# A change to a kernel

A Trainium2 kernel in raw Bass. Each change is traced through the code before it is run; then its result is given, and at the end why.

## The inputs

From the reference program:

~~~python
kernel_name = 'mk_decoder_preln_d1_seqx_r4_e0db53'
~~~

The reference program's inputs, by name, type and shape:

~~~text
x: float32 [64, 128, 512]
ctx_2048: float32 [64, 128, 512]
L0_attn_in_proj_w: float32 [2048, 512]
L0_attn_conv_w: float32 [1024, 1, 4]
L0_attn_conv_b: float32 [1024]
L0_attn_x_proj_w: float32 [160, 1024]
L0_attn_dt_proj_w: float32 [1024, 128]
L0_attn_dt_proj_b: float32 [1024]
L0_attn_A_log: float32 [1024, 16]
L0_attn_D: float32 [1024]
L0_attn_out_proj_w: float32 [512, 1024]
L0_xattn_w_in: float32 [384, 128]
L0_xattn_b_in: float32 [384]
L0_xattn_w_out: float32 [128, 128]
L0_xattn_b_out: float32 [128]
L0_xattn_w_ct: float32 [128, 128]
L0_xattn_b_ct: float32 [128]
L0_ffn_router_w: float32 [8, 512]
L0_ffn_down_w: float32 [8, 16, 512]
L0_ffn_up_w: float32 [8, 512, 16]
~~~

## The kernel

This version passes the check below. Parts that the changes do not touch are left out, as marked.

~~~python
import concourse.bass as bass
from concourse import mybir
from contextlib import ExitStack
def decoder_layer(nc, x_d, ctx_d, w_in_d, conv_w_d, conv_b_d, w_xt_d, w_xbc_d, w_dt_d, dt_b_d, a_log_d,
                  d_skip_d, w_outp_d, w_qk_d, b_qk_d, w_v_d, b_v_d, w_o_d, w_ct_d, b_ct_d,
                  w_router_d, w_down_d, w_up_d, ident_d, ident_bf_d, ident4_d, band_d, iota_d, out_d):
    F32, BF, U32 = mybir.dt.float32, mybir.dt.bfloat16, mybir.dt.uint32
    ALU, ACT, AX = mybir.AluOpType, mybir.ActivationFunctionType, mybir.AxisListType
    P = 128
    B, T, H = x_d.shape
    GB = 2
    NG = B // GB
    NT = GB * T
    KH = H // P
    I = w_outp_d.shape[1] * P
    NI = I // P
    NQ = NI // 2
    N = a_log_d.shape[2]
# ... lines 19 to 21 left out
    NE = w_router_d.shape[2]
    EPS = 1e-5
    NBLK = H // P
    WIN = 2 * P
    NEAR = P + 32
    RS = N // 2
# ... lines 28 to 35 left out
    PS_Y, PS_B, PS_ATT = 2, 3, 4
    NSPREAD = 6
    stack = ExitStack()
    with stack:
        def sb(name, shape, dt=F32):
            return stack.enter_context(nc.sbuf_tensor(name, shape, dt))
        def sem(name):
            return stack.enter_context(nc.semaphore(name))
# ... lines 44 to 47 left out
        w_xbc = sb("w_xbc", [P, NI, 2 * N])
# ... lines 49 to 60 left out
        w_router = sb("w_router", [P, KH, NE])
# ... lines 62 to 67 left out
        iota = sb("iota", [P, NE])
        neg_half = sb("neg_half", [P, GB])
        held = sb("held", [P, 2])
# ... lines 71 to 73 left out
        xt_a = sb("xt_a", [P, KH, NT])
        hc0 = sb("hc0", [P, NI, NT])
# ... lines 76 to 88 stand in the diff
        yz = sb("yz", [P, NI, NT])
        probs_mem = sb("probs_mem", [P, 4 * 4 * WIN])
# ... lines 91 to 98 left out
        zeros = sb("zeros", [P, 2 * GB])
        ln_sum = {k: sb("ln_sum_" + k, [P, GB]) for k in "ate"}
# ... lines 101 to 107 stand in the diff
                size *= d
            v = mem[:, at:at + size]
# ... lines 110 to 117 left out
        xt_e = part(probs_mem, GB * H, KH, NT)
        act_e = part(probs_mem, 2 * GB * H, NT)
        gated = part(probs_mem, 2 * GB * H + NT, NT)
        g_rep = part(probs_mem, 2 * GB * H + 2 * NT, GB, NE, 16)
        bc_d = nc.dram_tensor("bc_rows", (RS, 4 * NT), F32, kind="Internal").ap()
        ps = stack.enter_context(nc.psum_tensor("ps", [P, 8, 512], F32))
        w_loaded = sem("w_loaded")
        x_in, xres_in, x_out, enc_in = sem("x_in"), sem("xres_in"), sem("x_out"), sem("enc_in")
        win_in = [sem(f"win_in_{k}") for k in range(2)]
        const_done, setup_done, a_exp = sem("const_done"), sem("setup_done"), sem("a_exp")
        da_reset, st_open, bo_ps, bo_done, att_zero = sem("da_reset"), sem("st_open"), sem("bo_ps"), sem("bo_done"), sem("att_zero")
        ln_stat, ln_aggr, ln_eps, ln_rstd, ln_shift, ln_out = [
            {k: sem(f"{what}_{k}") for k in "ate"} for what in ("ln_stat", "ln_aggr", "ln_eps", "ln_rstd", "ln_shift", "ln_out")]
        xt_ps = {k: sem("xt_ps_" + k) for k in "ae"}
        xt_done = {k: sem("xt_done_" + k) for k in "ae"}
        hin_ps, gin_ps, tap3_done, tap_done, conv_done, u_done, gate_done, gate_act = [
            sem(k) for k in ("hin_ps", "gin_ps", "tap3_done", "tap_done", "conv_done", "u_done", "gate_done", "gate_act")]
        ts_ps, ts_done, bc_ps, bc_made, bc_out, da_zeroed = [
            sem(k) for k in ("ts_ps", "ts_done", "bc_ps", "bc_made", "bc_out", "da_zeroed")]
        bc_in = [sem(f"bc_in_{r}") for r in range(RS)]
        dt_ps, z_done, sp_abs, sp_exp, sp_ln, sp_one, sp_c, sp_d, dt_done, du_done = [
            sem(k) for k in ("dt_ps", "z_done", "sp_abs", "sp_exp", "sp_ln", "sp_one", "sp_c", "sp_d", "dt_done", "du_done")]
        da_done, dbx_done, h_done, hcd_done, hcp_done, hc_used = [
            sem(k) for k in ("da_done", "dbx_done", "h_done", "hcd_done", "hcp_done", "hc_used")]
        skip_done, y_done, ytr_ps, yz_done, outp_ps, x1_done = [
            sem(k) for k in ("skip_done", "y_done", "ytr_ps", "yz_done", "outp_ps", "x1_done")]
        xb_done, qk_ps, qk_done, v_ps, v_done = [sem(k) for k in ("xb_done", "qk_ps", "qk_done", "v_ps", "v_done")]
        s_ps, max_done, shift_ps, q_done, st_ps, p_done, o_ps, o_done = [
# ... lines 146 to 157 stand in the diff
                    (w_o, w_o_d), (w_ct, w_ct_d), (b_ct, b_ct_d), (w_router, w_router_d),
                    (w_down, w_down_d), (w_up, w_up_d), (ident, ident_d), (ident_bf, ident_bf_d), (ident4, ident4_d),
                    (band, band_d), (iota, iota_d)]
# ... lines 161 to 168 left out
        def reached(engine, semaphore, count):
            if not (isinstance(count, int) and count <= 0):
                engine.wait_ge(semaphore, count)
        @block.sync
        def _(sp):
            for dst, src in resident:
                sp.dma_start(dst[:], src).then_inc(w_loaded, 16)
            def rows(dram, g):
                return dram[bass.ds(g * GB, GB)].rearrange("b t h -> t b h")
            def piece(slot, p):
                sp.dma_start(w_in[:, slot], w_in_d[:, p]).then_inc(win_in[slot], 16)
            def spread(j, r):
# ... lines 181 to 185 left out
                sp.dma_start(bc[:, r].rearrange("p k t -> p (k t)"), bc_d[r].partition_broadcast(P)).then_inc(bc_in[r], 16)
            def context(i):
                reached(sp, ln_aggr["e"], i)
                sp.dma_start(enc[:], ctx_d[i]).then_inc(enc_in, 16)
            def iteration(g, cur, nxt, p1, p2):
                j = g + 1
                if nxt:
                    reached(sp, xt_ps["a"], j * 2)
                    sp.dma_start(x_new[:], rows(x_d, j)).then_inc(x_in, 16)
# ... lines 195 to 201 left out
                if nxt:
                    reached(sp, gin_ps, j * NQ)
                    piece(0, 1)
                if p2:
                    sp.wait_ge(x3_done, (g - 1) * GB)
                    sp.dma_start(rows(out_d, g - 2), x_att[:]).then_inc(x_out, 16)
                if nxt:
                    sp.wait_ge(hin_ps, j * NQ + 1)
                    piece(1, 2)
                    sp.wait_ge(hin_ps, j * NQ + 2)
                    piece(0, 3)
                    sp.wait_ge(gin_ps, j * NQ + 1)
                    piece(1, 4)
                    sp.wait_ge(hin_ps, j * NQ + 3)
# ... lines 216 to 218 left out
                if nxt:
                    sp.wait_ge(gin_ps, j * NQ + 2)
                    piece(1, 6)
# ... lines 222 to 229 stand in the diff
                    reached(sp, x2_done, g * GB)
                    sp.dma_start(x_res[:], rows(x_d, g)).then_inc(xres_in, 16)
# ... lines 232 to 234 left out
            with nc.Fori(2, NG - 2, 2, engines=bass.OrderedEngineSet([sp.engine])) as g:
# ... lines 236 to 241 left out
            sp.wait_ge(x_out, NG * 16)
        @block.gpsimd
        def _(pool):
# ... lines 245 to 254 stand in the diff
                                        ALU.pow).then_inc(ln_rstd[use], n)
            def times_b(g, s):
                ic, r = s // RS, s % RS
                q = ic // 2
                if s % (2 * RS) == 0:
                    pool.wait_ge(du_done, g * NQ + q + 1)
# ... lines 261 to 263 left out
                nc.gpsimd.tensor_tensor(
                    ring[:, s % RING, :].rearrange("p (n t) -> p n t", n=2),
                    du[:, q % 2, (ic % 2) * NT:(ic % 2 + 1) * NT].rearrange("p (n t) -> p n t", n=1)
                    .to_broadcast([P, 2, NT]),
                    bc[:, r, 0:2, :], ALU.mult).then_inc(dbx_done, 1)
            def times_c(g, s):
                pool.wait_ge(h_done, H0 + 1 + g * SG + s)
                nc.gpsimd.tensor_tensor(ring[:, s % RING, :], ring[:, s % RING, :],
                                        bc[:, s % RS, 2:4, :].rearrange("p a t -> p (a t)"),
                                        ALU.mult).then_inc(hcp_done, 1)
# ... lines 274 to 404 left out
        def _(act):
            act.wait_ge(w_loaded, ALL_W)
            nc.scalar.activation(a_neg[:], a_neg[:], ACT.Exp).then_inc(a_exp, 1)
            act.wait_ge(bo_ps, 1)
            nc.scalar.copy(w_o[0:32, 0, :], ps[0:32, 0, 0:P]).then_inc(bo_done, 1)
# ... lines 410 to 416 stand in the diff
                    act.wait_ge(dt_done, g * NQ + ic // 2 + 1)
                if (s - DAR) % SG in DVE_C:
                    reached(act, hcd_done, g * NDC + dvc(s - DAR + 1) if s >= DAR else (g - 1) * NDC + dvc(s - DAR + SG + 1))
                    nc.scalar.copy(ps[:, s % DAR, :].rearrange("p (k t) -> p k t", t=T)[:, :, 0:1],
                                   zeros[:].rearrange("p (k o) -> p k o", o=1)).then_inc(da_reset, 1)
                act.wait_ge(h_done, g * SG + s + 1)
                for n in (2 * r, 2 * r + 1):
                    nc.scalar.activation(
                        ps[:, s % DAR, (n % 2) * NT:(n % 2 + 1) * NT].rearrange("p (b t) -> p b t", b=GB)[:, :, 1:T],
                        delta[:, ic, :].rearrange("p (b t) -> p b t", b=GB)[:, :, 1:T], ACT.Exp,
                        scale=a_neg[:, ic, n:n + 1]).then_inc(da_done, 1)
# ... lines 428 to 431 left out
            def squares(use, g, b):
                i = g * GB + b
                if use == "a":
                    reached(act, yz_done, (g - 1) * NI)
                    reached(act, gate_done, g * NQ)
                    if b:
                        act.wait_ge(ln_aggr["a"], i)
                src = {"a": x_new, "t": x_res, "e": x_att}[use]
                act.wait_ge({"a": ln_stat["a"], "t": x1_done, "e": x2_done}[use], i + 1)
                nc.scalar.activation({"a": ps[:, PS_B, :], "t": ps[:, PS_ATT + b, :], "e": enc[:]}[use], src[:, b, :], ACT.Square,
                                     scale=-float(H), bias=ln_sum[use][:, b:b + 1],
                                     accum_out=ln_var[use][:, b:b + 1]).then_inc(ln_aggr[use], 1)
            def variance(use, g, b):
                act.wait_ge(ln_aggr[use], g * GB + b + 1)
                nc.scalar.activation(ln_rs[use][:, b:b + 1], ln_var[use][:, b:b + 1], ACT.Identity,
                                     scale=1.0 / H ** 3, bias=eps[:]).then_inc(ln_eps[use], 1)
            def normalise(use, g, b, dst, src, done):
                act.wait_ge(ln_shift[use], g * GB + b + 1)
                nc.scalar.activation(dst, src[:, b, :], ACT.Identity, scale=ln_rs[use][:, b:b + 1],
                                     bias=ln_nm[use][:, b:b + 1]).then_inc(done, 1)
# ... lines 452 to 459 left out
            def step_size(j, q):
                reached(act, du_done, (j - 1) * NQ + q + 1)
                reached(act, da_done, ((j - 1) * SG + 2 * RS * (q + 1)) * 2)
                act.wait_ge(dt_ps, j * NQ + q + 1)
                for a in range(2):
# ... lines 465 to 488 stand in the diff
                nc.scalar.activation(skip[:, ic % 2, :], u[:, ic, :], ACT.Identity,
                                     scale=d_skip[:, ic:ic + 1]).then_inc(skip_done, 1)
            def y_back(g, ic):
                if ic == 0:
                    reached(act, outp_ps, g * GB)
                act.wait_ge(ytr_ps, g * NI + ic + 1)
                nc.scalar.copy(yz[:, ic, :], ps[:, PS_B, 0:NT]).then_inc(yz_done, 1)
            def transposed(use, count, dst, bank):
                act.wait_ge(xt_ps[use], count)
                nc.scalar.copy(dst.rearrange("p a t -> p (a t)"), ps[:, bank, :]).then_inc(xt_done[use], 1)
            def tap3(j, q):
                act.wait_ge(hin_ps, j * NQ + q + 1)
                for a in range(2):
                    ic = 2 * q + a
                    reached(act, u_done, (j - 1) * NQ + q + 1)
                    nc.scalar.activation(hc0[:, ic, :], ps[:, PS_B, a * NT:(a + 1) * NT], ACT.Identity,
                                         scale=conv_w[:, ic, KC - 1:KC], bias=conv_b[:, ic:ic + 1]).then_inc(tap3_done, 1)
            def u_silu(j, q):
                act.wait_ge(conv_done, j * NI + 2 * q + 2)
                reached(act, du_done, (j - 1) * NQ + q + 1)
                reached(act, skip_done, (j - 1) * NI + 2 * q + 2)
                nc.scalar.activation(u[:, 2 * q:2 * q + 2, :], hc0[:, 2 * q:2 * q + 2, :],
                                     ACT.Silu).then_inc(u_done, 1)
            def gate_raw(j, q):
                reached(act, y_done, (j - 1) * NI + 2 * q + 2)
                act.wait_ge(gin_ps, j * NQ + q + 1)
                nc.scalar.copy(gate_t[:, :, 2 * q * P:(2 * q + 2) * P],
                               ps[:, PS_B, :].rearrange("p (b c) -> p b c", b=GB)).then_inc(gate_done, 1)
            def gate_silu(g, h):
                act.wait_ge(gate_done, g * NQ + 2 * h + 2)
                z = gate_t[:, :, 4 * h * P:4 * (h + 1) * P]
                nc.scalar.activation(z, z, ACT.Silu).then_inc(gate_act, 1)
            def ts_copy(j):
                act.wait_ge(ts_ps, j + 1)
# ... lines 523 to 530 stand in the diff
                transposed("a", j * 2 + k + 1, xt_a[:, 2 * k:2 * k + 2, :], PS_B)
            def attention(g, p2, b, what, n=0):
                i = (g - 1) * GB + b
                if what == "qk":
                    act.wait_ge(qk_ps, i * 4 + n + 1)
                    nc.scalar.activation(qk[:, n, :], ps[:, PS_ATT + n % 2, :], ACT.Identity,
                                         scale=0.25 if n < 2 else 1.0, bias=b_qk[:, n:n + 1]).then_inc(qk_done, 1)
                elif what == "v":
                    act.wait_ge(v_ps, i + 1)
                    nc.scalar.copy(v_aug[:, :, :, 0:DH].rearrange("p k h d -> p (k h) d"),
                                   ps[:, PS_ATT, :].rearrange("p (a d) -> p a d", d=DH)).then_inc(v_done, 1)
                elif what == "exp":
                    if b == 0 and n == 0 and p2:
                        act.wait_ge(x3_done, (g - 1) * GB)
# ... lines 545 to 547 left out
                    nc.scalar.activation(probs[:, :, blk, lo:hi], ps[:, PS_ATT:PS_ATT + 4, (n % 2) * WIN + lo:(n % 2) * WIN + hi],
                                         ACT.Exp).then_inc(p_done, 1)
                elif what == "o":
                    act.wait_ge(o_ps, i * 2 + n + 1)
                    nc.scalar.copy(o_sb[:, n, :], ps[:, PS_ATT, :]).then_inc(o_done, 1)
                else:
                    act.wait_ge(rden_done, i + 1)
# ... lines 555 to 561 stand in the diff
                nc.scalar.activation(act_e, ps[:, PS_ATT + 2, 0:NT], ACT.Silu).then_inc(act_done, 1)
            def iteration(g, cur, nxt, p1, p2):
                j = g + 1
# ... lines 565 to 577 left out
                if cur:
                    decays(g, 3)
                    gate_raw(g, 3)
# ... lines 581 to 585 left out
                if nxt:
                    squares("a", g + 1, 0)
# ... lines 588 to 593 left out
                    decays(g, 7)
                if p1:
# ... lines 596 to 602 stand in the diff
                    experts_x(g - 2, 1)
                if nxt:
                    squares("a", g + 1, 1)
# ... lines 606 to 608 left out
                if p1:
                    attention_x(g - 1, 0)
                    squares("t", g - 1, 1)
# ... lines 612 to 616 left out
                    router_exp(g - 2)
                if nxt:
# ... lines 619 to 625 stand in the diff
                if nxt:
                    variance("a", g + 1, 1)
# ... lines 628 to 642 left out
                if nxt:
# ... lines 644 to 650 stand in the diff
                    x_copy(j, 0)
# ... lines 652 to 665 left out
                    attention(g, p2, 0, "exp", 0)
                    attention(g, p2, 0, "exp", 1)
                if cur:
                    decays(g, 23)
                    decays(g, 24)
                if p1:
                    attention(g, p2, 0, "exp", 2)
                    attention(g, p2, 0, "exp", 3)
                if cur:
# ... lines 675 to 697 left out
                if p1:
                    attention(g, p2, 0, "wide")
# ... lines 700 to 709 left out
                if p1:
# ... lines 711 to 718 stand in the diff
                    decays(g, 35)
# ... lines 720 to 727 left out
                if nxt:
                    gate_raw(j, 0)
# ... lines 730 to 735 left out
                if nxt:
                    u_silu(j, 0)
# ... lines 738 to 744 stand in the diff
                    skip_term(g, 6)
                if p1:
                    squares("e", g - 1, 0)
# ... lines 748 to 750 left out
                if nxt:
                    gate_raw(j, 1)
# ... lines 753 to 813 left out
                if p1:
                    attention(g, p2, 1, "wide")
                if nxt:
# ... lines 817 to 847 stand in the diff
                    skip_term(j, 1)
# ... lines 849 to 860 left out
        def _(pe):
# ... lines 862 to 866 left out
            def transposed_x(g, k, cur, p1):
                j = g + 1
                if k == 0:
                    if p1:
                        pe.wait_ge(yz_done, g * NI)
                    if cur:
                        pe.wait_ge(gate_done, (g + 1) * NQ)
# ... lines 874 to 876 left out
                transposes("a", k, x_new, PS_B)
            def experts_in(g):
                pe.wait_ge(ln_out["e"], (g + 1) * GB)
# ... lines 880 to 886 stand in the diff
                last.then_inc(gt_ps, 1)
            def transposes(use, k, xn, bank):
                for kk in (2 * k, 2 * k + 1):
                    for b in range(GB):
                        at = (kk % 2) * NT + b * T
                        last = nc.tensor.transpose(ps[:, bank, at:at + T], xn[:, b, kk * P:(kk + 1) * P], ident[:])
                last.then_inc(xt_ps[use], 1)
            def near(n):
                for hp in range(4):
                    r = 32 * hp
                    nc.tensor.matmul(ps[:, PS_ATT + hp, 0:NJ * NEAR].rearrange("p (j w) -> p j w", j=NJ),
                                     ident4[r:r + 32, :], band[r:r + 32, 0:1, 0:NEAR].to_broadcast([32, NJ, NEAR]),
                                     start=True, stop=False, skip_group_check=True)
                for a, lo, hi in {0: ((0, 0, 64), (1, 0, 32)), NBLK - 1: ((2, P, NEAR), (3, P - 32, NEAR))}.get(n, ()):
                    for hp in range(4):
                        r = 32 * hp
                        nc.tensor.matmul(ps[32 * a:32 * a + 32, PS_ATT + hp, 0:NJ * NEAR].rearrange("p (j w) -> p j w", j=NJ)[:, :, lo:hi],
                                         ident_bf[r:r + 32, r:r + 32], band[r:r + 32, 3:4, 0:hi - lo].to_broadcast([32, NJ, hi - lo]),
                                         start=False, stop=False, skip_group_check=True)
# ... lines 906 to 912 left out
            def attention(g, p2, b, what, n=0):
                i = (g - 1) * GB + b
                if what == "proj":
# ... lines 916 to 918 left out
                    for j in (2 * n, 2 * n + 1):
                        if n:
                            pe.wait_ge(qk_done, i * 4 + j - 1)
                        nc.tensor.matmul(ps[:, PS_ATT + j % 2, :], w_qk[:, j, :], xb[:], start=True, stop=True).then_inc(qk_ps, 1)
# ... lines 923 to 928 left out
                elif what == "s":
                    if n == 0:
# ... lines 931 to 934 left out
                        elif p2:
                            pe.wait_ge(x3_done, (g - 1) * GB)
# ... lines 937 to 956 left out
                elif what == "st":
# ... lines 958 to 967 left out
                    for a, blk in enumerate(blks):
                        lo, hi, at = window(blk)
# ... lines 970 to 976 left out
                elif what == "av":
                    pe.wait_ge(p_done, i * 8 + 4 * n + 4)
                    for kb in range(NBLK):
                        lo, hi, at = window(kb)
# ... lines 981 to 993 left out
                elif what == "rep":
                    pe.wait_ge(rden_wide, i + 1)
                    for j in range(NJ):
                        for qb in range(NBLK):
                            at = (j * NBLK + qb) * 4
# ... lines 999 to 1006 left out
                else:
                    pe.wait_ge(enc_used, i + 1)
                    nc.tensor.matmul(ps[:, PS_ATT + 2, :], w_ct[:], o_sb[:, 0, :], start=True, stop=True).then_inc(ct_ps, 1)
# ... lines 1010 to 1027 left out
            def y_turn(g, ic, ahead):
# ... lines 1029 to 1033 left out
                elif ahead and ic == 5:
                    pe.wait_ge(bc_made, g + 2)
                elif ahead and ic == 6:
                    pe.wait_ge(z_done, (g + 1) * NI + 6)
                elif ahead:
                    pe.wait_ge(gate_done, (g + 2) * NQ)
# ... lines 1040 to 1052 left out
            def h_in(j, q, cur):
# ... lines 1054 to 1058 left out
                else:
                    pe.wait_ge(gate_done, j * NQ + q - 1)
# ... lines 1061 to 1067 left out
            def gate_in(j, q, cur):
# ... lines 1069 to 1073 left out
                elif q == 2:
                    if cur:
                        pe.wait_ge(yz_done, (j - 1) * NI + 7)
                    pe.wait_ge(z_done, j * NI + 6)
                else:
                    pe.wait_ge(z_done, (j + 1) * NI)
                pe.wait_ge(win_in[slot], 16 * (j * 4 + k + 1))
                for b in range(GB):
                    for k in range(KH):
                        last = nc.tensor.matmul(ps[:, PS_B, b * NT:(b + 1) * NT], xt_a[:, k, b * T:(b + 1) * T],
                                                w_in[:, slot, k, :], start=(k == 0), stop=(k == KH - 1))
                last.then_inc(gin_ps, 1)
            def ts_in(j, cur):
                if cur:
                    pe.wait_ge(yz_done, (j - 1) * NI + 5)
                pe.wait_ge(u_done, (j + 1) * NQ)
                for ic in range(NI):
                    last = nc.tensor.matmul(ps[:, PS_B, 0:NT], w_xt[:, ic, :], u[:, ic, :], start=(ic == 0), stop=(ic == NI - 1))
                last.then_inc(ts_ps, 1)
# ... lines 1093 to 1100 stand in the diff
                    if cur:
                        pe.wait_ge(yz_done, (j - 1) * NI + 6)
                    pe.wait_ge(bc_made, j + 1)
                elif q < 3:
                    pe.wait_ge(z_done, j * NI + 2 * q)
                else:
                    pe.wait_ge(gate_done, j * NQ + 3)
                pe.wait_ge(ts_done, j + 1)
                for a in range(2):
                    ic = 2 * q + a
                    last = nc.tensor.matmul(ps[:, PS_B, a * NT:(a + 1) * NT], w_dt[:, ic * P:(ic + 1) * P], ts[:],
                                            start=True, stop=True)
                last.then_inc(dt_ps, 1)
            def experts_down(g):
                pe.wait_ge(xt_done["e"], (g + 1) * 2)
                for k in range(KH):
                    last = nc.tensor.matmul(ps[:, PS_ATT + 2, 0:NT], w_down[:, k, :], xt_e[:, k, :], start=(k == 0), stop=(k == KH - 1))
                last.then_inc(down_ps, 1)
# ... lines 1119 to 1122 left out
                last.then_inc(logit_ps, 1)
            def experts_up(g):
                pe.wait_ge(gated_done, g + 1)
                for b in range(GB):
                    nc.tensor.matmul(ps[:, PS_ATT + 2 + b, :], gated[:, b * T:(b + 1) * T], w_up[:], start=True, stop=True).then_inc(up_ps, 1)
# ... lines 1128 to 1321 left out
            iteration(NG, False, False, True, True)
            iteration(NG + 1, False, False, False, True)
# ... lines 1324 to 1330 stand in the diff
            nc.vector.memset(ps[:, 0:DAR, :].rearrange("p s (n t) -> p s n t", t=T)[:, :, :, 0:1], 0.0).then_inc(da_zeroed, 1)
            dve.sem_inc(h_done, H0)
            dve.sem_inc(hc_used, U0)
            dve.wait_ge(att_zero, 3)
            def hold():
                nc.vector.tensor_copy(held[:, 0:1], neg_half[:, 0:1])
            def shift(use, g, b):
                dve.wait_ge(ln_rstd[use], g * GB + b + 1)
# ... lines 1339 to 1356 stand in the diff
                    nc.vector.tensor_tensor(du[:, q % 2, :], z, u[:, 2 * q:2 * q + 2, :].rearrange("p a t -> p (a t)"),
                                            ALU.mult).then_inc(du_done, 1)
            def times_c(g, s):
                dve.wait_ge(h_done, H0 + 1 + g * SG + s)
                nc.vector.tensor_tensor(ring[:, s % RING, :], ps[:, s % DAR, :],
                                        bc[:, s % RS, 2:4, :].rearrange("p a t -> p (a t)"),
                                        ALU.mult).then_inc(hcd_done, 1)
            def y_step(g, ic):
                dve.wait_ge(hc_used, U0 + g * SG + (ic + 1) * RS)
                dve.wait_ge(gate_act, g * 2 + ic // 4 + 1)
                reached(dve, ytr_ps, g * NI + ic - 1)
                nc.vector.tensor_tensor(yg[:, ic % 2], ps[:, PS_Y, 0:NT].rearrange("p (b c) -> p b c", b=GB),
                                        gate_t[:, :, ic * P:(ic + 1) * P], ALU.mult).then_inc(y_done, 1)
            def scan(g, s):
# ... lines 1371 to 1373 left out
                nc.vector.tensor_tensor_scan(state, ps[:, s % DAR, :], ring[:, s % RING, :], 0.0,
                                             ALU.mult, ALU.add).then_inc(h_done, 1)
            def experts_gated(g):
                dve.wait_ge(gt_ps, g + 1)
                dve.wait_ge(act_done, g + 1)
                nc.vector.tensor_tensor(gated, ps[:, PS_ATT + 3, 0:NT], act_e, ALU.mult).then_inc(gated_done, 1)
            def experts_add(g, b):
                dve.wait_ge(up_ps, g * GB + b + 1)
                nc.vector.tensor_tensor(x_att[:, b, :], ps[:, PS_ATT + 2 + b, :], x_att[:, b, :], ALU.add).then_inc(x3_done, 1)
# ... lines 1383 to 1387 left out
            def attention(g, b, what, n=0):
                i = (g - 1) * GB + b
                if what == "max":
                    dve.wait_ge(s_ps, i * 4 + n + 1)
                    nc.vector.tensor_reduce(
                        nmax[:, n].rearrange("p j (a r) -> p a j r", r=32)[:, :, :, DH],
                        ps[:, PS_ATT:PS_ATT + 4, 0:NJ * NEAR].rearrange("p a (j w) -> p a j w", j=NJ),
                        AX.X, ALU.max, negate=True).then_inc(max_done, 1)
                elif what == "addq":
                    for j in range(NJ):
                        dve.wait_ge(shift_ps, i * 2 + j + 1)
                        nc.vector.tensor_tensor(qk[:, j, :], ps[:, PS_ATT + j, :], qk[:, j, :], ALU.add).then_inc(q_done, 1)
                elif what == "rden":
                    dve.wait_ge(den_ps, i + 1)
                    nc.vector.reciprocal(rden[:].rearrange("p (j a) -> p j a", j=NJ), ps[:, PS_ATT + 2:PS_ATT + 4, DH:512:32]).then_inc(rden_done, 1)
                elif what == "on":
                    for j in range(NJ):
                        dve.wait_ge(rrep_ps, i * 2 + j + 1)
                        nc.vector.tensor_tensor(o_sb[:, j, :], ps[:, PS_ATT + 2 + j, :], o_sb[:, j, :], ALU.mult).then_inc(on_done, 1)
                elif what == "enc":
                    dve.wait_ge(enc_in, (i + 1) * 16)
                    dve.wait_ge(wo_ps, i + 1)
                    nc.vector.scalar_tensor_tensor(o_sb[:, 0, :], ps[:, PS_ATT + 3, :], 0.0, enc[:],
                                                   ALU.max, ALU.mult).then_inc(enc_used, 1)
                else:
                    dve.wait_ge(ct_ps, i + 1)
                    if b == 0:
# ... lines 1415 to 1475 stand in the diff
                dve.wait_ge(tap3_done, j * NI + (ic // 2) * 2 + 2)
                for s in range(1, KC):
                    if s > 1:
                        dve.wait_ge(tap_done, (j * NI + ic) * 2 + s - 1)
                    nc.vector.scalar_tensor_tensor(acc[:, :, s:T], src[:, :, 0:T - s],
                                                   conv_w[:, ic, KC - 1 - s:KC - s], acc[:, :, s:T],
                                                   ALU.mult, ALU.add).then_inc(tap_done if s < KC - 1 else conv_done, 1)
            def iteration(g, cur, nxt, p1, p2):
# ... lines 1484 to 1561 left out
                if cur:
                    soft_step(1, g, 2)
# ... lines 1564 to 1569 stand in the diff
                if nxt:
                    conv(j, 0)
# ... lines 1572 to 1576 left out
                if cur:
                    times_c(g, 25)
                    scan(g, 26)
# ... lines 1580 to 1585 stand in the diff
                if p1:
                    attention(g, 0, "rden")
                if cur:
                    soft_step(4, g, 2)
# ... lines 1590 to 1614 left out
                if p1:
                    attention(g, 1, "max", 0)
# ... lines 1617 to 1623 stand in the diff
                    conv(j, 4)
                if cur:
# ... lines 1626 to 1639 left out
                if cur:
                    times_c(g, 41)
                    scan(g, 42)
                    y_step(g, 4)
                    scan(g, 43)
# ... lines 1645 to 1653 stand in the diff
                    conv(j, 7)
# ... lines 1655 to 1685 left out
                if nxt:
                    soft_step(1, j, 0)
                if cur:
# ... lines 1689 to 1703 stand in the diff
                    soft_step(3, j, 1)
# ... lines 1705 to 1717 left out
def kernel(**inputs):
# ... lines 1719 to 1723 left out
    P, DH, NHEAD, NJ = 128, 16, 8, 2
# ... lines 1725 to 1751 left out
    feeds = {
# ... lines 1753 to 1767 left out
        "iota": np.tile(np.arange(8, dtype=np.float32), (P, 1)),
# ... lines 1769 to 1776 left out
~~~

## The check

Each version is built for the chip and then run in the instruction-level simulator with its race detector on. The run must end, and the outputs must be finite and agree with the reference within bounds. A version can fail by a data race, a semaphore race, a deadlock, NaN or inf, wrong values, a read of memory that it has not written, or a refusal by the build. The simulator fills memory that was never written with NaN and refuses most reads of bytes that still belong to an earlier tile.

## Change 1, to the kernel above

~~~diff
--- before.py
+++ after.py
@@ -76,13 +76,12 @@
         u = sb("u", [P, NI, NT])
         gate_t = sb("gate_t", [P, GB, I])
         ts = sb("ts", [P, NT])
-        bc_sb = sb("bc_sb", [2 * N, NT])
+        bc_sb = sb("bc_sb", [P, NT // 4])
         bc = sb("bc", [P, RS, 4, NT])
         delta = sb("delta", [P, NI, NT])
         du = sb("du", [P, 2, 2 * NT])
-        soft = sb("soft", [P, 2 * NT])
-        tmp = sb("tmp", [P, 2 * NT])
-        lnv = sb("lnv", [P, 2 * NT])
+        soft = sb("soft", [P, 4 * NT])
+        tmp = sb("tmp", [P, 4 * NT])
         ring = sb("ring", [P, RING, 2 * NT])
         skip = sb("skip", [P, 2, NT])
         yg = sb("yg", [P, 2, GB, P])
@@ -101,7 +100,7 @@
         ln_var = {k: sb("ln_var_" + k, [P, GB]) for k in "ate"}
         ln_nm = {k: sb("ln_nm_" + k, [P, GB]) for k in "ate"}
         ln_rs = {k: sb("ln_rs_" + k, [P, GB]) for k in "ate"}
-        small = sb("small", [P, 8 * 16 * GB])
+        small = sb("small", [P, 128])
         def part(mem, at, *dims):
             size = 1
             for d in dims:
@@ -146,12 +145,12 @@
             sem(k) for k in ("s_ps", "max_done", "shift_ps", "q_done", "st_ps", "p_done", "o_ps", "o_done")]
         den_ps, rden_done, rden_wide, rrep_ps, on_done, wo_ps, enc_used, ct_ps, x2_done = [
             sem(k) for k in ("den_ps", "rden_done", "rden_wide", "rrep_ps", "on_done", "wo_ps", "enc_used", "ct_ps", "x2_done")]
-        down_ps, act_done, logit_ps, small_done, lexp_done, gate_step, grep_done, gt_ps, gated_done, up_ps, x3_done = [
-            sem(k) for k in ("down_ps", "act_done", "logit_ps", "small_done", "lexp_done", "gate_step", "grep_done",
+        down_ps, act_done, logit_ps, small_done, lexp_done, gate_set, gt_ps, gated_done, up_ps, x3_done = [
+            sem(k) for k in ("down_ps", "act_done", "logit_ps", "small_done", "lexp_done", "gate_set",
                              "gt_ps", "gated_done", "up_ps", "x3_done")]
         H0 = DAR
         U0 = RING
-        NSMALL = 13 - 4 + GB
+        NSMALL = 6 + 2 * GB
         resident = [(conv_w, conv_w_d), (conv_b, conv_b_d), (w_xt, w_xt_d),
                     (w_xbc, w_xbc_d), (w_dt, w_dt_d), (dt_b, dt_b_d), (a_neg, a_log_d), (d_skip, d_skip_d),
                     (w_outp, w_outp_d), (w_qk, w_qk_d), (b_qk, b_qk_d), (w_v, w_v_d), (b_v, b_v_d),
@@ -222,8 +221,10 @@
                     sp.wait_ge(hin_ps, j * NQ + 4)
                     piece(0, 7)
                     sp.wait_ge(bc_made, j + 1)
-                    sp.dma_start(bc_d.rearrange("r (k t) -> (r k) t", k=4), bc_sb[:]).then_inc(bc_out, 16)
-                    sp.wait_ge(bc_out, (j + 1) * 16)
+                    for c in range(4):
+                        sp.dma_start(bc_d.rearrange("r (k t) -> (r k) t", k=4)[:, c * (NT // 4):(c + 1) * (NT // 4)],
+                                     bc_sb[2 * N * c:2 * N * (c + 1), :]).then_inc(bc_out, 16)
+                    sp.wait_ge(bc_out, (j + 1) * 64)
                     for r in range(NSPREAD):
                         spread(j, r)
                 if cur:
@@ -245,10 +246,11 @@
             nc.gpsimd.memset(neg_half[:], -0.5).then_inc(const_done, 1)
             nc.gpsimd.memset(eps[:], EPS).then_inc(const_done, 1)
             nc.gpsimd.memset(zeros[:], 0.0).then_inc(const_done, 1)
+            nc.gpsimd.memset(small[:, 84:128], -1.0).then_inc(const_done, 1)
             nc.gpsimd.memset(v_aug[:, :, :, DH + 1:32], 0.0).then_inc(att_zero, 1)
             nc.gpsimd.memset(v_aug[:, :, :, DH:DH + 1], 1.0).then_inc(att_zero, 1)
             nc.gpsimd.memset(nmax[:], 0.0).then_inc(att_zero, 1)
-            pool.wait_ge(const_done, 3)
+            pool.wait_ge(const_done, 4)
             def rstd(use, g, b, n=1):
                 pool.wait_ge(ln_eps[use], g * GB + b + n)
                 nc.gpsimd.tensor_tensor(ln_rs[use][:, b:b + n], ln_rs[use][:, b:b + n], neg_half[:, 0:n],
@@ -410,7 +412,7 @@
             act.wait_ge(bo_done, 1)
             act.wait_ge(setup_done, 2)
             act.wait_ge(da_zeroed, 1)
-            act.wait_ge(const_done, 3)
+            act.wait_ge(const_done, 4)
             def decays(g, s):
                 ic, r = s // RS, s % RS
                 if s % (2 * RS) == 0:
@@ -465,24 +467,22 @@
                     ic = 2 * q + a
                     nc.scalar.activation(delta[:, ic, :], ps[:, PS_B, a * NT:(a + 1) * NT], ACT.Identity,
                                          bias=dt_b[:, ic:ic + 1]).then_inc(z_done, 1)
-            def soft_exp(g, q):
-                pq = g * NQ + q
-                reached(act, sp_c, pq)
-                reached(act, sp_ln, pq)
-                act.wait_ge(z_done, g * NI + 2 * q + 2)
-                nc.scalar.activation(soft[:], delta[:, 2 * q:2 * q + 2, :].rearrange("p a t -> p (a t)"), ACT.Abs).then_inc(sp_abs, 1)
-                act.wait_ge(sp_abs, pq + 1)
+            def soft_exp(g, h):
+                pp = g * 2 + h
+                reached(act, dt_done, pp * 2)
+                act.wait_ge(z_done, g * NI + 4 * h + 4)
+                nc.scalar.activation(soft[:], delta[:, 4 * h:4 * h + 4, :].rearrange("p a t -> p (a t)"), ACT.Abs).then_inc(sp_abs, 1)
+                act.wait_ge(sp_abs, pp + 1)
                 nc.scalar.activation(soft[:], soft[:], ACT.Exp, scale=-1.0).then_inc(sp_exp, 1)
-            def soft_one(g, q):
-                pq = g * NQ + q
-                act.wait_ge(sp_exp, pq + 1)
-                reached(act, sp_d, pq)
+            def soft_one(g, h):
+                pp = g * 2 + h
+                act.wait_ge(sp_exp, pp + 1)
+                reached(act, sp_d, pp * 2)
                 nc.scalar.activation(tmp[:], soft[:], ACT.Identity, bias=1.0).then_inc(sp_one, 1)
-            def soft_ln(g, q):
-                pq = g * NQ + q
-                act.wait_ge(sp_exp, pq + 1)
-                reached(act, dt_done, pq)
-                nc.scalar.activation(lnv[:], soft[:], ACT.Ln, bias=1.0).then_inc(sp_ln, 1)
+            def soft_ln(g, h):
+                pp = g * 2 + h
+                act.wait_ge(sp_c, pp * 2 + 2)
+                nc.scalar.activation(soft[:], soft[:], ACT.Ln, bias=1.0).then_inc(sp_ln, 1)
             def skip_term(g, ic):
                 act.wait_ge(u_done, g * NQ + ic // 2 + 1)
                 reached(act, hc_used, U0 + g * SG + (ic - 2) * RS + 2)
@@ -523,8 +523,8 @@
                 nc.scalar.copy(ts[:], ps[:, PS_B, 0:NT]).then_inc(ts_done, 1)
             def bc_rows(j):
                 act.wait_ge(bc_ps, j + 1)
-                reached(act, bc_out, j * 16)
-                nc.scalar.copy(bc_sb[:], ps[0:2 * N, PS_B, 0:NT]).then_inc(bc_made, 1)
+                reached(act, bc_out, j * 64)
+                nc.scalar.copy(bc_sb[:], ps[:, PS_B, 0:NT // 4]).then_inc(bc_made, 1)
             def experts_x(g, k):
                 transposed("e", g * 2 + k + 1, xt_e[:, 2 * k:2 * k + 2, :], PS_ATT + 2 + k)
             def x_copy(j, k):
@@ -555,7 +555,7 @@
                     nc.scalar.copy(rden_rep.rearrange("p (a r) -> p a r", r=32),
                                    rden[:].rearrange("p (a r) -> p a r", r=1).to_broadcast([P, NBLK * NHEAD, 32])).then_inc(rden_wide, 1)
             def router_exp(g):
-                act.wait_ge(small_done, g * NSMALL + 2 + GB)
+                act.wait_ge(small_done, g * NSMALL + 2)
                 nc.scalar.activation(small[:, 64:64 + GB * NE], small[:, 64:64 + GB * NE], ACT.Exp).then_inc(lexp_done, 1)
             def experts_silu(g):
                 act.wait_ge(down_ps, g + 1)
@@ -596,7 +596,7 @@
                     squares("t", g - 1, 0)
                     variance("t", g - 1, 0)
                 if cur:
-                    soft_exp(g, 2)
+                    soft_exp(g, 1)
                     decays(g, 8)
                     decays(g, 9)
                 if p2:
@@ -619,7 +619,7 @@
                     variance("a", g + 1, 0)
                 if cur:
                     decays(g, 12)
-                    soft_one(g, 2)
+                    soft_one(g, 1)
                 if p1:
                     attention(g, p2, 0, "qk", 1)
                     attention(g, p2, 0, "qk", 2)
@@ -644,7 +644,7 @@
                     x_norm(j, 1)
                 if cur:
                     decays(g, 17)
-                    soft_ln(g, 2)
+                    soft_ln(g, 1)
                 if p1:
                     variance("t", g - 1, 1)
                 if nxt:
@@ -711,8 +711,6 @@
                     attention(g, p2, 1, "qk", 2)
                 if cur:
                     decays(g, 33)
-                    soft_exp(g, 3)
-                    soft_one(g, 3)
                     skip_term(g, 5)
                     decays(g, 34)
                     y_back(g, 2)
@@ -738,7 +736,6 @@
                     u_silu(j, 1)
                 if cur:
                     gate_silu(g, 1)
-                    soft_ln(g, 3)
                     decays(g, 40)
                     decays(g, 41)
                     y_back(g, 3)
@@ -817,31 +814,26 @@
                     step_size(j, 0)
                 if cur:
                     decays(g, 59)
-                if nxt:
-                    soft_exp(j, 0)
-                if cur:
                     decays(g, 60)
                 if nxt:
                     step_size(j, 1)
                 if cur:
                     decays(g, 61)
                 if nxt:
-                    soft_one(j, 0)
                     step_size(j, 2)
                 if cur:
                     decays(g, 62)
                     y_back(g, 6)
                 if nxt:
+                    soft_exp(j, 0)
+                    gate_raw(j, 2)
+                    soft_one(j, 0)
+                if p1:
+                    squares("e", g - 1, 1)
+                if cur:
+                    decays(g, 63)
+                if nxt:
                     soft_ln(j, 0)
-                    soft_exp(j, 1)
-                    gate_raw(j, 2)
-                    soft_one(j, 1)
-                if p1:
-                    squares("e", g - 1, 1)
-                if cur:
-                    decays(g, 63)
-                if nxt:
-                    soft_ln(j, 1)
                 if p1:
                     variance("e", g - 1, 1)
                 if nxt:
@@ -880,7 +872,7 @@
                 for k in range(2):
                     transposes("e", k, xn_e, PS_ATT + 2 + k)
             def experts_gate(g):
-                pe.wait_ge(grep_done, g + 1)
+                pe.wait_ge(gate_set, g + 1)
                 for b in range(GB):
                     last = nc.tensor.transpose(ps[:, PS_ATT + 3, b * T:(b + 1) * T],
                                                g_rep[:, b].rearrange("p e i -> p (e i)"), ident[:])
@@ -1093,8 +1085,10 @@
             def bc_in_rows(j):
                 pe.wait_ge(ts_done, j + 1)
                 for ic in range(NI):
-                    last = nc.tensor.matmul(ps[0:2 * N, PS_B, 0:NT], w_xbc[:, ic, :], u[:, ic, :],
-                                            start=(ic == 0), stop=(ic == NI - 1))
+                    for c in range(4):
+                        last = nc.tensor.matmul(ps[2 * N * c:2 * N * (c + 1), PS_B, 0:NT // 4], w_xbc[:, ic, :],
+                                                u[:, ic, c * (NT // 4):(c + 1) * (NT // 4)],
+                                                start=(ic == 0), stop=(ic == NI - 1), skip_group_check=True)
                 last.then_inc(bc_ps, 1)
             def dt_in(j, q, cur):
                 if q == 0:
@@ -1324,7 +1318,7 @@
         @block.vector
         def _(dve):
             dve.wait_ge(a_exp, 1)
-            dve.wait_ge(const_done, 3)
+            dve.wait_ge(const_done, 4)
             nc.vector.tensor_scalar(a_neg[:], a_neg[:], -1.0, None, ALU.mult).then_inc(setup_done, 1)
             nc.vector.tensor_scalar(b_qk[:, 0:NJ], b_qk[:, 0:NJ], 0.25, None, ALU.mult).then_inc(setup_done, 1)
             dve.wait_ge(bo_done, 1)
@@ -1339,18 +1333,19 @@
                 nc.vector.tensor_scalar(ln_nm[use][:, b:b + 1], ln_sum[use][:, b:b + 1], ln_rs[use][:, b:b + 1], -1.0 / H,
                                         ALU.mult, ALU.mult).then_inc(ln_shift[use], 1)
             def soft_step(s, g, q):
-                pq = g * NQ + q
+                pq, pp = g * NQ + q, g * 2 + q // 2
                 z = delta[:, 2 * q:2 * q + 2, :].rearrange("p a t -> p (a t)")
+                at = slice((q % 2) * 2 * NT, (q % 2 + 1) * 2 * NT)
                 if s == 1:
-                    dve.wait_ge(sp_one, pq + 1)
-                    nc.vector.scalar_tensor_tensor(tmp[:], tmp[:], 1.0, soft[:], ALU.subtract, ALU.subtract).then_inc(sp_c, 1)
+                    dve.wait_ge(sp_one, pp + 1)
+                    nc.vector.scalar_tensor_tensor(tmp[:, at], tmp[:, at], 1.0, soft[:, at], ALU.subtract, ALU.subtract).then_inc(sp_c, 1)
                 elif s == 2:
                     dve.wait_ge(sp_c, pq + 1)
-                    nc.vector.scalar_tensor_tensor(z, z, 0.0, tmp[:], ALU.max, ALU.subtract).then_inc(sp_d, 1)
+                    nc.vector.scalar_tensor_tensor(z, z, 0.0, tmp[:, at], ALU.max, ALU.subtract).then_inc(sp_d, 1)
                 elif s == 3:
                     dve.wait_ge(sp_d, pq + 1)
-                    dve.wait_ge(sp_ln, pq + 1)
-                    nc.vector.tensor_tensor(z, z, lnv[:], ALU.add).then_inc(dt_done, 1)
+                    dve.wait_ge(sp_ln, pp + 1)
+                    nc.vector.tensor_tensor(z, z, soft[:, at], ALU.add).then_inc(dt_done, 1)
                 else:
                     dve.wait_ge(dt_done, pq + 1)
                     dve.wait_ge(u_done, pq + 1)
@@ -1415,61 +1410,48 @@
                         reached(dve, x_out, (g - 1) * 16)
                     nc.vector.scalar_tensor_tensor(x_att[:, b, :], ps[:, PS_ATT + 2, :], b_ct[:], x_res[:, b, :],
                                                    ALU.add, ALU.add, accum_out=ln_sum["e"][:, b:b + 1]).then_inc(x2_done, 1)
-            lg = small[:, 0:GB * NE].rearrange("p (b e) -> p b e", b=GB)
-            top = small[:, 32:32 + GB * NE].rearrange("p (b e) -> p b e", b=GB)
-            ex = small[:, 64:64 + GB * NE].rearrange("p (b e) -> p b e", b=GB)
-            tot, rtot = small[:, 96:96 + GB], small[:, 100:100 + GB]
-            idx = small[:, 128:128 + GB * NE].bitcast(U32).rearrange("p (b e) -> p b e", b=GB)
-            idf = small[:, 160:160 + 2 * GB].rearrange("p (b s) -> p b s", b=GB)
-            eq = small[:, 168:168 + 2 * GB * NE].rearrange("p (b s e) -> p b s e", b=GB, s=2)
-            wt = small[:, 208:208 + GB * NE].rearrange("p (b e) -> p b e", b=GB)
-            wt_rep = small[:, 208:208 + GB * NE].rearrange("p (b e o) -> p b e o", b=GB, o=1)
+            mx, tot, rtot = small[:, 0:GB], small[:, GB:2 * GB], small[:, 2 * GB:3 * GB]
+            top = small[:, 8:8 + GB * NE].rearrange("p (b e) -> p b e", b=GB)
+            ex = small[:, 24:24 + GB * NE].rearrange("p (b e) -> p b e", b=GB)
+            left = small[:, 40:40 + GB * 14].rearrange("p (b e) -> p b e", b=GB)
+            two = small[:, 84:84 + GB * NE].rearrange("p (b e) -> p b e", b=GB)
+            wt = small[:, 100:100 + GB * 14].rearrange("p (b e) -> p b e", b=GB)
+            def wide(v):
+                return v.rearrange("p (e i) -> p e i", i=1).to_broadcast([P, NE, 16])
             def router(j, part):
                 def after(k):
                     dve.wait_ge(small_done, j * NSMALL + k)
+                lg = ps[:, PS_ATT + 3, 0:GB * NE].rearrange("p (b e) -> p b e", b=GB)
                 if part == 0:
                     dve.wait_ge(logit_ps, j + 1)
-                    nc.vector.tensor_copy(lg, ps[:, PS_ATT + 3, 0:GB * NE].rearrange("p (b e) -> p b e", b=GB)).then_inc(small_done, 1)
+                    nc.vector.tensor_reduce(mx, lg, AX.X, ALU.max).then_inc(small_done, 1)
                     after(1)
-                    hold()
-                    for b in range(GB):
-                        nc.vector.max(top[:, b, :], lg[:, b, :]).then_inc(small_done, 1)
-                    after(1 + GB)
-                    nc.vector.tensor_tensor(ex, ps[:, PS_ATT + 3, 0:GB * NE].rearrange("p (b e) -> p b e", b=GB),
-                                            top[:, :, 0:1].to_broadcast([P, GB, NE]), ALU.subtract).then_inc(small_done, 1)
+                    nc.vector.tensor_tensor(ex, lg, mx.rearrange("p (b o) -> p b o", o=1).to_broadcast([P, GB, NE]),
+                                            ALU.subtract).then_inc(small_done, 1)
                     return
-                n = 2 + GB
                 dve.wait_ge(lexp_done, j + 1)
                 nc.vector.tensor_reduce(tot, ex, AX.X, ALU.add).then_inc(small_done, 1)
-                after(n + 1)
+                after(3)
                 nc.vector.reciprocal(rtot, tot).then_inc(small_done, 1)
-                after(n + 2)
-                nc.vector.tensor_tensor(wt, ex, rtot.rearrange("p (b o) -> p b o", o=1).to_broadcast([P, GB, NE]),
+                after(4)
+                nc.vector.tensor_tensor(wt[:, :, 0:NE], ex, rtot.rearrange("p (b o) -> p b o", o=1).to_broadcast([P, GB, NE]),
                                         ALU.mult).then_inc(small_done, 1)
-                after(n + 3)
+                after(5)
                 hold()
                 for b in range(GB):
-                    nc.vector.max(top[:, b, :], wt[:, b, :])
-                nc.vector.tensor_copy(held[:, 1:2], neg_half[:, 0:1]).then_inc(small_done, 1)
-                after(n + 4)
+                    nc.vector.max(top[:, b, :], wt[:, b, 0:NE]).then_inc(small_done, 1)
+                after(5 + GB)
+                nc.vector.tensor_copy(two[:, :, 0:2], top[:, :, 0:2]).then_inc(small_done, 1)
+                after(6 + GB)
                 hold()
                 for b in range(GB):
-                    nc.vector.max_index(idx[:, b, :], top[:, b, :], wt[:, b, :])
-                nc.vector.tensor_copy(held[:, 1:2], neg_half[:, 0:1]).then_inc(small_done, 1)
-                after(n + 5)
-                nc.vector.tensor_copy(idf, idx[:, :, 0:2]).then_inc(small_done, 1)
-                after(n + 6)
-                for s in range(2):
-                    last = nc.vector.tensor_tensor(
-                        eq[:, :, s, :], iota[:].rearrange("p (o e) -> p o e", o=1).to_broadcast([P, GB, NE]),
-                        idf[:, :, s:s + 1].to_broadcast([P, GB, NE]), ALU.is_equal)
-                last.then_inc(small_done, 1)
-                after(n + 7)
-                nc.vector.tensor_tensor(eq[:, :, 0, :], eq[:, :, 0, :], eq[:, :, 1, :], ALU.add).then_inc(gate_step, 1)
-                dve.wait_ge(gate_step, j * 2 + 1)
-                nc.vector.tensor_tensor(wt, wt, eq[:, :, 0, :], ALU.mult).then_inc(gate_step, 1)
-                dve.wait_ge(gate_step, j * 2 + 2)
-                nc.vector.tensor_copy(g_rep, wt_rep.to_broadcast([P, GB, NE, 16])).then_inc(grep_done, 1)
+                    nc.vector.match_replace(out=left[:, b, :], in_to_replace=two[:, b, :], in_values=wt[:, b, :],
+                                            imm_value=0.0).then_inc(small_done, 1)
+                after(6 + 2 * GB)
+                last = None
+                for b in range(GB):
+                    last = nc.vector.tensor_tensor(g_rep[:, b], wide(wt[:, b, 0:NE]), wide(left[:, b, 0:NE]), ALU.subtract)
+                last.then_inc(gate_set, 1)
             def conv(j, ic):
                 acc = hc0[:, ic, :].rearrange("p (b t) -> p b t", b=GB)
                 src = ps[:, PS_B, (ic % 2) * NT:(ic % 2 + 1) * NT].rearrange("p (b t) -> p b t", b=GB)
@@ -1564,6 +1546,8 @@
                     scan(g, 21)
                     scan(g, 22)
                     soft_step(2, g, 2)
+                    soft_step(1, g, 3)
+                    soft_step(2, g, 3)
                     scan(g, 23)
                     scan(g, 24)
                     times_c(g, 23)
@@ -1580,6 +1564,7 @@
                     y_step(g, 2)
                     scan(g, 27)
                     soft_step(3, g, 2)
+                    soft_step(3, g, 3)
                     scan(g, 28)
                     times_c(g, 28)
                     scan(g, 29)
@@ -1617,7 +1602,6 @@
                 if cur:
                     y_step(g, 3)
                     scan(g, 38)
-                    soft_step(1, g, 3)
                 if p1:
                     attention(g, 1, "max", 1)
                 if nxt:
@@ -1645,9 +1629,7 @@
                     scan(g, 44)
                     times_c(g, 44)
                     scan(g, 45)
-                    soft_step(2, g, 3)
                     scan(g, 46)
-                    soft_step(3, g, 3)
                     soft_step(4, g, 3)
                 if nxt:
                     conv(j, 6)
@@ -1689,15 +1671,15 @@
                     scan(g, 61)
                 if nxt:
                     soft_step(2, j, 0)
+                    soft_step(1, j, 1)
+                    soft_step(2, j, 1)
                 if p1:
                     attention(g, 1, "x2")
                 if cur:
                     scan(g, 62)
                 if nxt:
                     soft_step(3, j, 0)
-                    soft_step(1, j, 1)
                     soft_step(4, j, 0)
-                    soft_step(2, j, 1)
                 if cur:
                     scan(g, 63)
                 if nxt:
~~~

### Trace

1. The hunks in order.
 - Buffers: `bc_sb` becomes [P, NT//4], `soft` and `tmp` become [P, 4*NT], `lnv` goes, and `small` becomes [P, 128].
 - Semaphores: `gate_set` replaces `gate_step` and `grep_done`; NSMALL = 6 + 2*GB.
 - Sync: four stores of `bc_sb` on `bc_out`, with a wait for (j+1)*64.
 - Pool: memset of `small[:, 84:128]` to -1; `const_done` waits go to 4 on Pool, Scalar and Vector.
 - Scalar: `soft_exp`, `soft_one` and `soft_ln` work on halves h; `bc_rows` copies 128 partitions; `router_exp` waits for 2. Calls for q=3 go, and calls for j move later.
 - PE: `experts_gate` waits on `gate_set`; `bc_in_rows` writes four 32-partition blocks of bank PS_B.
 - Vector: `soft_step` uses slices `at`; the router is rewritten with `match_replace`; `soft_step` calls for q=3 and for j,1 move earlier.

2. Sizes. 2*N*4 = 128 gives N = 16, 2*N = 32 and RS = 8. GB = 2 and T = 128 give NT = 256. NE*16 = 128 gives NE = 8. The `soft_step` calls with q = 0..3 give NQ = 4 and NI = 8, and SG = NI*RS = 64. Per-partition growth is soft +2048, tmp +2048, lnv -2048, bc_sb -768, small -512, which is +768 bytes. The total cannot be formed because many allocations are left out.

3. `bc_in_rows`: do interleaved groups break each other? Outputs are `ps[32c:32c+32, PS_B, 0:64]`, c = 0..3, with start at ic = 0. The Trainium skill's PSUM page says that `first_mm` clears the bits per bank and quadrant written, so c = 1 leaves the bits of c = 0 alone. Matmuls complete in program order, so the last one's `bc_ps` covers all 32. The copy `ps[:, PS_B, 0:NT // 4]` reads exactly these bytes.

4. `bc_sb` stores: block c, rows 32c..32c+31, goes to DRAM columns 64c..64c+63 of the 32 rows. That restores the [32, 256] layout. Four DMAs give 64 per j. The spreads wait for (j+1)*64, which only full completion of all four can meet, and the next copy waits for `bc_out` j*64. This closes on those two waits.

5. `const_done`: four memsets, each with one increment, and all waits ask for 4. The pads of `two` and `wt` are therefore written before the router runs on Vector.

6. Reuse of `soft` and `tmp`: `soft_exp(g,h)` waits for `dt_done` pp*2, so every earlier step 3 has read `soft`. `soft_one` waits for `sp_d` pp*2, so every earlier step 2 has read `tmp`. `soft_ln` overwrites `soft` in place and waits `sp_c, pp * 2 + 2`, so both halves have been read by step 1. No data race appears here.

7. Does the new wait in `soft_ln` suit the call order? Take g = 0, h = 1, so pp = 1 and the wait is `sp_c` >= 4. Each `soft_step(1, ...)` adds one: q = 0 and q = 1 give 2, q = 2 gives 3, and q = 3 gives 4. The fourth therefore comes only from `soft_step(1, g, 3)`.

8. Where does Vector issue it? The order is `soft_step(1, g, 2)`, then `scan(g, 21)`, `scan(g, 22)`, `soft_step(2, g, 2)`, `soft_step(1, g, 3)`. Vector must pass scan 22 first. The scan reads `ps[:, s % DAR, :]`, the decay factors that Scalar writes in `decays(g, s)`, with `da_done` +1 for each of the two activations. The wait inside `scan` stands in lines left out. The pairing is visible all the same: `decays` waits for `h_done` >= g*SG + s + 1, and with H0 = DAR that is completion of scan s - DAR. Scan 22 thus consumes decays 22.

9. Where does Scalar issue decays 22? The order printed is `decays(g, 17)`, `soft_ln(g, 1)`, `variance("t", ...)`, `x_copy(j, 0)`, a left-out stretch, attention exps 0 and 1, `decays(g, 23)`. Calls 18 to 22 belong between 17 and 23 and so follow `soft_ln(g, 1)`. Could 22 be issued before 17? `decays(g, 22)` would need `scan(g, 20)` if DAR = 2 (banks 0 and 1 below PS_Y = 2), and scan 20 needs decays 20. The sequence is serial.

10. The state at g = 0: Scalar stands at `soft_ln(0, 1)` with `sp_c` = 3 at most, waiting for 4. Decays up to 17 have run, so Vector can finish scans only up to 17 and stops at scan 18, before any `soft_step(1, 0, 3)`. If `soft_step(1, 0, 2)` lies beyond that scan, `sp_c` is only 2, which changes nothing. Scalar waits for Vector and Vector for Scalar. The removed form waited on `sp_exp` and `dt_done`, and wrote a separate `lnv`, so no such edge existed before. This is a cycle on every schedule.

11. The other half, `soft_ln(j, 0)`, waits for `sp_c` j*4 + 2. Scalar has issued decays 63 before it. Vector issues scan 61, step 2 of q 0, then `soft_step(1, j, 1)` before scan 62. `soft_one(j, 0)` comes after decays 62, whose scan 60 precedes `soft_step(1, j, 0)`. No cycle there, so the prologue for j = 0 gets through and iteration 0 is reached.

12. Router counts: max reduce 1, subtract 2, `tot` 3, `rtot` 4, `wt` 5, two maxes 7, `two` 8, two replaces 10. NSMALL = 10, which agrees. With pads of -1, `match_replace` zeroes the two top weights and matches the other six entries against pads; `wt` minus `left` keeps the top two. The scheme holds.

13. Router addresses: `ex` is now `small[:, 24:40]`, yet `router_exp` still runs Exp on `small[:, 64:64 + GB * NE]`, columns 64..79. On its first run columns 64..67 belong to `left`, written only later, and 68..79 are written by nobody. That is a read of unwritten memory, and `ex` would never be exponentiated. The router runs under p2 for group g-2, so not before iteration 2.

14. Ranking. Two faults are certain in the text. The unwritten read needs iteration 2, while the wait cycle of step 10 stops Scalar and Vector in iteration 0, around scan 18. The forecast is a deadlock, met before the router is ever reached.

Verdict before the run: it deadlocks (chance of passing: 2 in 100).

### Result

The version deadlocked.

~~~text
DeadlockException: Deadlock detected!
simulate(): machine quiescent with 37 timeline(s) still parked — deadlock:
  core 0 I-112: parked on SemWait { wait: SyncWait { sync_type: semaphore, id: 137, ant_name: Some("hin_ps"), wait_mode: sem_ge_imm, wait_value: Some(5), wait_reg: None }, receive_overhead_ns: 0 }
  core 0 I-14247: parked on SemWait { wait: SyncWait { sync_type: semaphore, id: 169, ant_name: Some("da_done"), wait_mode: sem_ge_imm, wait_value: Some(38), wait_reg: None }, receive_overhead_ns: 11 }
  core 0 I-2382: parked on SemWait { wait: SyncWait { sync_type: semaphore, id: 165, ant_name: Some("sp_c"), wait_mode: sem_ge_imm, wait_value: Some(4), wait_reg: None }, receive_overhead_ns: 8 }
  core 0 I-572: parked on SemWait { wait: SyncWait { sync_type: semaphore, id: 171, ant_name: Some("h_done"), wait_mode: sem_ge_imm, wait_value: Some(21), wait_reg: None }, receive_overhead_ns: 35 }
[cut]
~~~

## Trying a fix

Steps 7 to 10 hold. Scalar's `sp_c` wait for 4 is `soft_ln(0, 1)`; Vector's `da_done` wait for 38 = 2 * 19 is scan 18. `soft_ln` belongs after `decays(g, 24)`, whose `h_done` wait covers scan 22. Step 13's stale columns 64..79 in `router_exp` become 24..39.

~~~diff
--- before.py
+++ after.py
@@ -557,5 +557,5 @@
             def router_exp(g):
                 act.wait_ge(small_done, g * NSMALL + 2)
-                nc.scalar.activation(small[:, 64:64 + GB * NE], small[:, 64:64 + GB * NE], ACT.Exp).then_inc(lexp_done, 1)
+                nc.scalar.activation(small[:, 24:24 + GB * NE], small[:, 24:24 + GB * NE], ACT.Exp).then_inc(lexp_done, 1)
             def experts_silu(g):
                 act.wait_ge(down_ps, g + 1)
@@ -645,5 +645,4 @@
                 if cur:
                     decays(g, 17)
-                    soft_ln(g, 1)
                 if p1:
                     variance("t", g - 1, 1)
@@ -669,4 +668,5 @@
                     decays(g, 23)
                     decays(g, 24)
+                    soft_ln(g, 1)
                 if p1:
                     attention(g, p2, 0, "exp", 2)
~~~

Once scan 22 is done, Vector reaches `soft_step(1, g, 3)` without further decays, so `sp_c` can reach 4. `soft_step(3, g, 2)` comes only after scan 27, so the later logarithm still precedes its need. Exp now uses the router's own `ex`, and no semaphore count or space changes. The remaining risk is a third fault, in the new router or the split stores, which the deadlock hid; the printed lines show none. Chance of passing: 84 in 100.

The patched version passed the check.

The pass confirms that the order is free of deadlock and that Exp can use columns 24..39; neither edit was run alone, and nothing ran on a chip. The patch cures both faults and adds no wait. It gives up the logarithm's early place, between decays 17 and 18. After `decays(g, 23)` would likely do too. Tying 38 to scan 18 leaned on the left-out wait in `scan`, and `h_done` covering scan 22 on DAR = 2.

## Why change 1 failed

The deciding rule comes from the code: each engine's stream is in order, and a wait must not stand ahead of the work that its increment depends on. Before the change, `soft_ln` waited on `sp_exp` and `dt_done` and wrote `lnv`, so it needed no `sp_c`. The Trainium skill's page on debugging hangs names an unsatisfiable set of semaphore waits as a cause on a chip. For the second fault: when a buffer is laid out anew, every engine's slice must move with it.

The trace in hindsight. The forecast was right. Step 10 decided it, on the counts of steps 7 to 9.

Steps 8 and 9 rested on left-out lines for the wait inside `scan` and the place of decays 18 to 22, and took DAR = 2 from the bank layout. The messages fit all three. They also fit step 11: the prologue gets through and iteration 0 is reached.

Step 13's second fault was never reached in the failing run. The patched version mends it together with the order, so no run shows that fault alone.

To carry over. When a change makes one engine wait for a further increment of another, as here where a merged half waits for both quarters, find where the other engine issues the last increment, and check that the waiting engine has already issued everything that the other needs to get there.
